# A change to a kernel

A Trainium2 kernel in raw Bass. Each change is traced through the code before it is run; then its result is given, and at the end why.

## The inputs

From the reference program:

~~~python
kernel_name = 'mk_seq_postln_d2_jaxref_r8_3fba18'
~~~

The reference program's inputs, by name, type and shape:

~~~text
L0_attn_x: float32 [16, 512, 128]
L0_attn_miu_x: float32 [1, 1, 128]
L0_attn_lambda_: float32 [5, 1, 1, 128]
L0_attn_A_lora: float32 [128, 160]
L0_attn_B_lora: float32 [5, 32, 128]
L0_attn_td_miu: float32 [1, 1, 128]
L0_attn_td_A: float32 [128, 64]
L0_attn_td_B: float32 [64, 128]
L0_attn_u: float32 [2, 64]
L0_attn_Wr: float32 [128, 128]
L0_attn_Wk: float32 [128, 128]
L0_attn_Wv: float32 [128, 128]
L0_attn_Wg: float32 [128, 128]
L0_attn_Wo: float32 [128, 128]
L0_attn_gn_gamma: float32 [128]
L0_attn_gn_beta: float32 [128]
L0_ffn_Wv: float32 [128, 128]
L0_ffn_bv: float32 [128]
L0_ffn_Wg: float32 [8, 128]
L0_ffn_bg: float32 [8]
L0_ffn_Wp: float32 [8, 8, 128]
L0_ffn_alpha: float32 []
L0_ffn_g_r: float32 [8]
L0_ffn_b_r: float32 [8]
L0_ffn_g_c: float32 [8]
L0_ffn_b_c: float32 [8]
L0_ffn_W1: float32 [8, 32, 128]
L0_ffn_b1: float32 [8, 32]
L0_ffn_W2: float32 [8, 128, 32]
L0_ffn_b2: float32 [8, 128]
L1_attn_W_z: float32 [128, 128]
L1_attn_b_z: float32 [128]
L1_attn_W_h: float32 [128, 128]
L1_attn_b_h: float32 [128]
L1_ffn_Wr: float32 [128, 8]
L1_ffn_br: float32 [8]
L1_ffn_W1: float32 [8, 128, 512]
L1_ffn_b1: float32 [8, 512]
L1_ffn_W2: float32 [8, 512, 128]
L1_ffn_b2: float32 [8, 128]
~~~

## The kernel

This version passes the check below. Parts that the changes do not touch are left out, as marked.

~~~python
from contextlib import ExitStack
import concourse.bass as bass
from concourse import mybir
ALU = mybir.AluOpType
ACT = mybir.ActivationFunctionType
F32 = mybir.dt.float32
F32R = mybir.dt.float32r
U32 = mybir.dt.uint32
AX_X = mybir.AxisListType.X
P = 128
T = 512
B = 16
SUB = T // P
HEADS, HS = 2, 64
RANK = 32
MIXES = 5
TD = 64
E0, INNER, PROTO = 8, 32, 8
E1, HID = 8, 512
CAP = B * T * 2 // E1
SLOTS = E1 * CAP
LEVELS = 6
TILE = 512
DEEP = 4
EPS = 1e-5
BIG = 1.0e30
FIELDS = [
# ... lines 28 to 37 left out
WIDTH = sum(w for _, w in FIELDS)
ROW = P + 2
KT = HID // P
EXPERT_WIDTH = 2 * HID + KT + 1
def build_network(nc, x_t, params, masks, experts, out):
    with ExitStack() as ctx:
        buffers = [ctx]
        def sb(name, shape, dt=F32):
            return buffers[-1].enter_context(nc.sbuf_tensor(name, shape, dt))
        def sems(text):
            return {n: ctx.enter_context(nc.semaphore(n)) for n in text.split()}
        slots_in = nc.dram_tensor("slots_in", [SLOTS, ROW], F32, kind="Internal").ap()
        parts = nc.dram_tensor("parts", [B * P * 2 * SUB, P], F32, kind="Internal").ap()
        par = sb("par", [P, WIDTH])
        col, at = {}, 0
        for name, w in FIELDS:
            col[name] = (at, w)
            at += w
        def p(name, lo=0, hi=None, parts=P):
            start, w = col[name]
            return par[0:parts, start + lo:start + (w if hi is None else hi)]
# ... lines 59 to 160 left out
        bank = {n: ctx.enter_context(nc.psum_tensor(n, [P, T], F32))
                for n in ("mix0", "mix1", "ffn0", "ffn1", "tail", "gru")}
        wkv_banks = ctx.enter_context(nc.psum_tensor("wkv_banks", [P, 2 * T], F32))
        wkv0, wkv1 = wkv_banks[:, 0:T], wkv_banks[:, T:2 * T]
        by_head = wkv_banks[:, :].rearrange("p (h n t) -> p h n t", h=HEADS, t=64)[:, :, 0:SUB, :]
        mix0, mix1 = bank["mix0"], bank["mix1"]
        ffn0, ffn1, tail, gru_bank = bank["ffn0"], bank["ffn1"], bank["tail"], bank["gru"]
        by_token = gru_bank[:, :].rearrange("p (c n) -> p c n", c=SUB)
        few = gru_bank[:, 0:SUB * E1]
        sem = sems(
            "passed params_in masks_in zeroed_slots zeroed_parts cleared alpha_tanh setup_dve setup_pe setup_done"
            " x_in_loaded dx_ready x_mixed_ready lora_ps lora_ready miu_ps mixed_part mixed_ready"
            " td_ps td_ready w_ps exp_w_ready decay_ready k_ps key_ready r_ps recep_ready v_ps value_ready g_ps g_read gate_ready"
            " x_res_loaded level_ps att_copied level_scaled off_ps off_ready key_t_ps key_rows_ready intra_ps"
            " kv_ps state_step state_ready y_ps gn_ms_ready gn_var_ready gn_rstd_ready gn_rows_ready gn_ps gn_out_ready"
# ... lines 176 to 188 left out
        def w1_of(half, s, m):
            return half[:, s, m * P:(m + 1) * P]
        def w2_of(half, s, k):
            return half[:, s, HID + k * P:HID + (k + 1) * P]
        def b1_of(s, m):
            return expert_par[:, s, 2 * HID + m:2 * HID + m + 1]
        def b2_of(s):
            return expert_par[:, s, 2 * HID + KT:2 * HID + KT + 1]
# ... lines 197 to 214 left out
        out_stored = (sem["out_stored0"], sem["out_stored1"])
        def past(eng, signal, value):
            if not (isinstance(value, int) and value <= 0):
                eng.wait_ge(signal, value)
        def turns(eng, count, turn, peeled=1):
            for n in range(peeled):
                turn(n, n == 0, False)
            with eng.Fori(peeled, count - 1) as n:
                turn(n, False, False)
            turn(count - 1, False, True)
        def experts_sp(sp):
            def weights(e, s):
                sp.dma_start(expert_par[:, s, :], experts[e]).then_inc(w_loaded[s], 16)
            def load(g, b):
                sp.dma_start(tile_in[:, b, :, :], slot_tiles_in[g]).then_inc(slots_loaded[b], 16)
# ... lines 230 to 234 left out
            def turn(pair, first, final):
                for u in range(tiles_turn):
                    g = pair * tiles_turn + u
                    if not (final and u >= tiles_turn - 2):
                        sp.wait_ge(sem["slot_t_ready"], g + 1)
                        load(g + 2, u % 2)
                    if u == 1 and not first:
                        sp.wait_ge(sem["down_t_ready"], g - 1)
                        weights(pair * 2 + 1, 1)
                    if u == tiles_per + 1 and not final:
                        sp.wait_ge(sem["down_t_ready"], g - 1)
                        weights(pair * 2 + 2, 0)
            turns(sp, E1 // 2, turn)
        def experts_pe(pe):
            mm = pe.matmul
            def transpose_tile(g, b):
                past(pe, sem["slot_t_ready"], g - 1)
                pe.wait_ge(slots_loaded[b], (g - b) * 8 + 16)
                for r in range(SUB):
                    last = pe.transpose(turn_banks[b][:, r * P:(r + 1) * P], tile_in[:, b, r, 0:P], p("ident"))
                last.then_inc(sem["slot_t_ps"], 1)
            def down(g, b, s):
                pe.wait_ge(sem["act_split_ready"], g * KT + KT)
                past(pe, sem["down_t_ready"], g)
                for k in range(KT):
                    mm(down_bank[:, :], w2_of(w_high, s, k), act_high[:, b, k, :], start=(k == 0), stop=False)
                    mm(down_bank[:, :], w2_of(w_high, s, k), act_low[:, b, k, :], start=False, stop=False)
                    last = mm(down_bank[:, :], w2_of(w_low, s, k), act_high[:, b, k, :], start=False, stop=(k == KT - 1))
                last.then_inc(sem["down_ps"], 1)
            def turn_back(g, b):
                pe.wait_ge(sem["down_t_ready"], g + 1)
                past(pe, sem["exp_out_ready"], g)
                for r in range(SUB):
                    last = pe.transpose(back_bank[:, r * P:(r + 1) * P], down_t[:, b, r * P:(r + 1) * P], p("ident"))
                last.then_inc(sem["out_rows_ps"], 1)
            pe.wait_ge(sem["gate_ready"], B)
            pe.wait_ge(sem["x1_ready"], B)
            pe.wait_ge(sem["x2_ready"], B)
            pe.wait_ge(sem["normed_ready"], B)
            pe.wait_ge(sem["rank_ps"], B)
            pe.wait_ge(sem["slots_ready"], B)
            transpose_tile(0, 0)
            def turn(pair, first, final):
                for u in range(tiles_turn):
                    g, b, s = pair * tiles_turn + u, u % 2, u // tiles_per
                    if u % tiles_per == 0:
                        pe.wait_ge(sem["w_split_ready"], pair * 2 + s + 1)
                    pe.wait_ge(sem["slot_t_ready"], g + 1)
                    for m in range(KT):
                        past(pe, sem["act_ready"], (g - 1) * KT + m + 1)
                        mm(up_banks[m][:, :], w1_of(w_high, s, m), tile_high[:, b, :], start=True, stop=False)
                        mm(up_banks[m][:, :], w1_of(w_high, s, m), tile_low[:, b, :], start=False, stop=False)
                        mm(up_banks[m][:, :], w1_of(w_low, s, m), tile_high[:, b, :], start=False, stop=True).then_inc(sem["up_ps"], 1)
                    if not (final and u == tiles_turn - 1):
                        transpose_tile(g + 1, 1 - b)
                    if not (first and u <= 1):
                        turn_back(g - 2, b)
                    if not (first and u == 0):
                        down(g - 1, 1 - b, (u - 1) // tiles_per % 2)
            turns(pe, E1 // 2, turn)
            final_tile = E1 * tiles_per - 1
            turn_back(final_tile - 1, 0)
            down(final_tile, 1, 1)
            turn_back(final_tile, 1)
        def experts_act(act):
            def high(g, b, m):
                act.wait_ge(sem["act_ready"], g * KT + m + 1)
                nc.scalar.copy(act_high[:, b, m, :], act_h[:, b, m, :]).then_inc(sem["act_high_ready"], 1)
            def add_bias(g, b, s):
                act.wait_ge(sem["down_ps"], g + 1)
                past(act, sem["out_rows_ps"], g - 1)
                nc.scalar.activation(down_t[:, b, :], down_bank[:, :], ACT.Identity, bias=b2_of(s)).then_inc(sem["down_t_ready"], 1)
            def weights_high(expert, s, loads):
                act.wait_ge(w_loaded[s], 16 * loads)
                past(act, sem["down_ps"], (expert - 1) * tiles_per)
                nc.scalar.copy(w_high[:, s, :], expert_par[:, s, 0:2 * HID]).then_inc(sem["w_high_ready"], 1)
            def turn(pair, first, final):
                for u in range(tiles_turn):
                    g, b, s = pair * tiles_turn + u, u % 2, u // tiles_per
                    for m in range(KT):
                        act.wait_ge(sem["up_ps"], g * KT + m + 1)
                        if m == 0:
                            past(act, sem["down_ps"], g - 1)
                        nc.scalar.activation(act_h[:, b, m, :], up_banks[m][:, :], ACT.Gelu, bias=b1_of(s, m)).then_inc(sem["act_ready"], 1)
                        if m >= 1:
                            high(g, b, m - 1)
                    high(g, b, KT - 1)
                    if not (first and u == 0):
                        add_bias(g - 1, 1 - b, (u - 1) // tiles_per % 2)
                    if u == 2:
                        weights_high(pair * 2 + 1, 1, pair + 1)
                    if u == tiles_per + 2 and not final:
                        weights_high(pair * 2 + 2, 0, pair + 2)
# ... lines 328 to 332 left out
            def take_tile(g, b, place):
                dve.wait_ge(sem["slot_t_ps"], g + 1)
                past(dve, sem["up_ps"], (g - 1) * KT)
                v.tensor_copy(tile_high[:, b, :], turn_banks[b][:, :]).then_inc(sem["tile_high_ready"], 1)
                past(dve, exp_stored[b], (g - b) * 32 - 192)
                v.tensor_copy(tile_dest[:, place, :], tile_in[:, b, :, P])
                v.tensor_copy(tile_gate[:, place, :], tile_in[:, b, :, P + 1])
                dve.wait_ge(sem["tile_high_ready"], g + 1)
                v.tensor_tensor(tile_low[:, b, :], turn_banks[b][:, :], tile_high[:, b, :], ALU.subtract).then_inc(sem["slot_t_ready"], 1)
            def low(g, b, m):
                dve.wait_ge(sem["act_high_ready"], g * KT + m + 1)
                v.tensor_tensor(act_low[:, b, m, :], act_h[:, b, m, :], act_high[:, b, m, :], ALU.subtract).then_inc(sem["act_split_ready"], 1)
            def weights_low(expert, s):
                dve.wait_ge(sem["w_high_ready"], expert + 1)
                v.tensor_tensor(w_low[:, s, :], expert_par[:, s, 0:2 * HID], w_high[:, s, :], ALU.subtract).then_inc(sem["w_split_ready"], 1)
            def gated_rows(g, b, place):
                dve.wait_ge(sem["out_rows_ps"], g + 1)
                past(dve, exp_stored[b], (g - b) * 32)
                gates = tile_gate[:, place, :].unsqueeze(2).to_broadcast([P, SUB, P])
                v.tensor_tensor(tile_out[:, b, :, :], back_bank[:, :].rearrange("p (r c) -> p r c", r=SUB), gates,
                                ALU.mult).then_inc(sem["exp_out_ready"], 1)
            def turn(pair, first, final):
                for u in range(tiles_turn):
                    g, b = pair * tiles_turn + u, u % 2
                    low(g, b, 0)
                    low(g, b, 1)
                    if not (final and u == tiles_turn - 1):
                        take_tile(g + 1, 1 - b, (u + 1) % tiles_turn)
                    if not (first and u <= 1):
                        gated_rows(g - 2, b, (u - 2) % tiles_turn)
                    low(g, b, 2)
                    low(g, b, 3)
                    if u == 2:
                        weights_low(pair * 2 + 1, 1)
                    if u == tiles_per + 2 and not final:
                        weights_low(pair * 2 + 2, 0)
# ... lines 369 to 374 left out
        def experts_pool(pool):
            pool.wait_ge(sem["zeroed_parts"], 16 * B)
            def turn(pair, first, final):
                for u in range(tiles_turn):
                    g, b = pair * tiles_turn + u, u % 2
                    pool.wait_ge(sem["exp_out_ready"], g + 1)
                    pool.sem_inc(sem["passed"], 1)
                    for r in range(SUB):
                        nc.gpsimd.indirect_dma_start(
                            parts, bass.IndirectOffsetOnAxis(ap=tile_dest[:, u, r:r + 1], axis=0), tile_out[:, b, r, :], None,
                            bounds_check=B * P * 2 * SUB - 1, oob_is_err=False).then_inc(exp_stored[b], 16)
            turns(pool, E1 // 2, turn)
        def last_sp(sp):
            for s in range(2):
                sp.wait_ge(exp_stored[s], 64 * (E1 * tiles_per // 2))
            def turn(quad, first, final):
                for n in range(DEEP):
                    row = quad * DEEP + n
                    past(sp, sem["pair_sum_ready"], row - DEEP + 1)
                    sp.dma_start(part_in[:, n, :, :].rearrange("p k n -> p (k n)"), parts_rows[row]).then_inc(parts_loaded[n], 16)
            turns(sp, B // DEEP, turn)
        def last_pool(pool):
            def sum_pair(row, n):
                s = n % 2
                pool.wait_ge(parts_loaded[n], (row - n) * (16 // DEEP) + 16)
                past(pool, sem["comb_ready"], row - 1)
                nc.gpsimd.tensor_tensor(pair_sum[:, s, :], part_in[:, n, 0, :], part_in[:, n, 1, :], ALU.add).then_inc(sem["pair_sum_ready"], 1)
            sum_pair(0, 0)
            def turn(quad, first, final):
                for n in range(DEEP):
                    row = quad * DEEP + n
                    if not (final and n == DEEP - 1):
                        sum_pair(row + 1, (n + 1) % DEEP)
                    pool.wait_ge(sem["last_var_ready"], row + 1)
                    nc.gpsimd.tensor_tensor(last_rstd[:, n, :], last_var[:, n, :], powers[:, 0, 0:SUB], ALU.pow).then_inc(sem["last_rstd_ready"], 1)
            turns(pool, B // DEEP, turn)
        def last_dve(dve):
            v = nc.vector
            def statistics(row, n):
                dve.wait_ge(sem["pair_sum_ready"], row + 1)
                past(dve, sem["y_out_ready"], row - DEEP + 1)
                kept = x3_kept[:, row, :, :] if isinstance(row, int) else x3_kept[:, bass.ds(row, 1), :, :]
                kept = kept.rearrange("p c n -> p (c n)") if isinstance(row, int) else kept.rearrange("p o c n -> p (o c n)")
                v.tensor_tensor(y_rows[:, n, :, :].rearrange("p c n -> p (c n)"), pair_sum[:, n % 2, :], kept, ALU.add).then_inc(sem["comb_ready"], 1)
                dve.wait_ge(sem["comb_ready"], row + 1)
# ... lines 420 to 427 left out
                dve.wait_ge(sem["mean_ready"], row + 1)
                v.tensor_scalar(last_var[:, n, :], mean_var[:, n, :, 1], EPS, None, ALU.add).then_inc(sem["last_var_ready"], 1)
            def shifts(row, n):
                dve.wait_ge(sem["last_rstd_ready"], row + 1)
                v.scalar_tensor_tensor(shift[:, n, :], mean_var[:, n, :, 0], -1.0, last_rstd[:, n, :], ALU.mult, ALU.mult).then_inc(sem["shift_ready"], 1)
            def turn(quad, first, final):
                for n in range(DEEP):
                    row = quad * DEEP + n
                    statistics(row, n)
                    if not (first and n == 0):
                        shifts(row - 1, (n - 1) % DEEP)
            turns(dve, B // DEEP, turn)
            shifts(B - 1, DEEP - 1)
        def last_act(act):
            def turn(quad, first, final):
                for n in range(DEEP):
                    row, s = quad * DEEP + n, n % 2
                    act.wait_ge(sem["shift_ready"], row + 1)
                    past(act, out_stored[s], (quad * 2 + n // 2) * 16)
                    for c in range(SUB):
                        ins = nc.scalar.activation(y_out[:, s, c, :], y_rows[:, n, c, :], ACT.Identity,
                                                   scale=last_rstd[:, n, c:c + 1], bias=shift[:, n, c:c + 1])
                    ins.then_inc(sem["y_out_ready"], 1)
                    act.wait_ge(sem["y_out_ready"], row + 1)
                    act.dma_start(out[row].rearrange("(c p) n -> p c n", p=P), y_out[:, s, :, :]).then_inc(out_stored[s], 16)
# ... lines 453 to 456 left out
        ROUTER_STEPS = 9
        ROUTE_STEPS = 5
        PICK_STEPS = 12
        T_SQ, T_VAR, T_ROWS, T_GATED, T_O, T_VAR1, T_X1 = 12, 13, 18, 19, 20, 21, 21
        MIX, WKV, FFN, GRU, PICK = range(5)
        SP_ORDER = (
            (MIX, 0, 0), (WKV, 7, 1), (MIX, 2, 0),
        )
        PE_ORDER = (
            (WKV, 0, 1), (FFN, 11, 3), (WKV, 18, 2), (WKV, 1, 1), (MIX, 2, 0), (FFN, 12, 3), (WKV, 2, 1),
            (MIX, 3, 0), (WKV, 20, 2), (WKV, 3, 1), (FFN, 13, 3), (MIX, 4, 0), (GRU, 0, 3), (GRU, 1, 3),
            (WKV, 21, 2), (WKV, 4, 1), (MIX, 5, 0), (WKV, 5, 1), (FFN, 0, 2), (FFN, 1, 2), (MIX, 6, 0),
            (WKV, 6, 1), (GRU, 4, 3), (FFN, 3, 2), (MIX, 7, 0), (WKV, 7, 1), (MIX, 8, 0), (WKV, 8, 1),
            (WKV, 9, 1), (GRU, 6, 3), (FFN, 5, 2), (WKV, 10, 1), (MIX, 9, 0), (MIX, 11, 0), (MIX, 13, 0),
            (GRU, 9, 3), (FFN, 9, 2), (FFN, 10, 2), (MIX, 16, 0),
        )
        ACT_ORDER = (
            (FFN, 11, 3), (WKV, 19, 2), (MIX, 2, 0), (WKV, 20, 2), (GRU, 0, 3), (GRU, 1, 3), (WKV, 21, 2),
            (FFN, 0, 2), (FFN, 1, 2), (GRU, 4, 3), (WKV, 7, 1), (FFN, 4, 2), (WKV, 8, 1), (GRU, 6, 3),
            (FFN, 6, 2), (MIX, 8, 0), (MIX, 10, 0), (WKV, 12, 1), (MIX, 12, 0), (PICK, 1, 3), (MIX, 13, 0),
            (MIX, 14, 0), (FFN, 9, 2), (MIX, 16, 0),
        )
        DVE_ORDER = (
            (MIX, 0, 0), (WKV, 0, 1), (MIX, 1, 0), (WKV, 18, 2), (WKV, 1, 1), (GRU, 12, 4), (FFN, 12, 3),
            (WKV, 19, 2), (WKV, 2, 1), (MIX, 3, 0), (MIX, 20, 1), (WKV, 3, 1), (FFN, 13, 3), (MIX, 4, 0),
            (WKV, 21, 2), (WKV, 4, 1), (GRU, 1, 3), (MIX, 5, 0), (GRU, 2, 3), (WKV, 5, 1), (GRU, 3, 3),
            (FFN, 1, 2), (MIX, 6, 0), (WKV, 6, 1), (GRU, 5, 3), (FFN, 2, 2), (MIX, 7, 0), (WKV, 7, 1),
            (WKV, 9, 1), (FFN, 4, 2), (GRU, 7, 3), (FFN, 6, 2), (PICK, 0, 3), (FFN, 8, 2), (GRU, 11, 3),
            (WKV, 13, 1), (FFN, 10, 2), (FFN, 11, 2),
        )
        POOL_ORDER = (
            (WKV, 21, 2), (MIX, 4, 0), (GRU, 16, 4), (GRU, 5, 3), (FFN, 2, 2), (MIX, 5, 0), (FFN, 5, 2),
            (GRU, 10, 3), (MIX, 6, 0), (MIX, 7, 0), (MIX, 8, 0), (WKV, 13, 1), (FFN, 12, 2),
        )
        FILL = 5
        def picked(j):
            return slice(1, 2) if isinstance(j, int) and j == B - 1 else slice(0, 1) if isinstance(j, int) and j < 0 else slice(0, 2)
        def pipeline(eng, stages, order):
            def turn(i):
                for stage, step, lag in order:
                    row = i - lag
                    if not isinstance(i, int) or -(stage == PICK) <= row < B:
                        stages[stage](step, row)
            for i in range(FILL):
                turn(i)
            with eng.Fori(FILL, B) as i:
                turn(i)
            for i in range(B, B + FILL - 1):
                turn(i)
        @block.sync
        def _(sp):
            sp.dma_start(par[:, :], params).then_inc(sem["params_in"], 16)
            sp.dma_start(mask[:, :, :], masks).then_inc(sem["masks_in"], 16)
            empty_slots = slots_in.rearrange("(n p r) c -> n p r c", p=P, r=16)
            def mix(step, j):
                if step == 0:
                    sp.wait_ge(sem["mixed_ready"], MIXES * j)
                    sp.dma_start(x_in[:, 1:T + 1], x_t[j]).then_inc(sem["x_in_loaded"], 16)
                if step == 2:
                    sp.wait_ge(sem["cleared"], 2)
                    sp.dma_start(parts_rows[j], no_output[:, :]).then_inc(sem["zeroed_parts"], 16)
                    if isinstance(j, int) and j < 2:
                        half = SLOTS // (P * 16) // 2
                        for n in range(j * half, (j + 1) * half):
                            sp.dma_start(empty_slots[n], empty_slot[:, :].unsqueeze(1).to_broadcast([P, 16, ROW])).then_inc(sem["zeroed_slots"], 16)
            def wkv(step, j):
                if step == 7:
                    sp.wait_ge(sem["o_ps"], j)
                    sp.dma_start(x_res[:, :], x_t[j]).then_inc(sem["x_res_loaded"], 16)
            def ffn(step, j):
                pass
            def gru(step, j):
                pass
            pipeline(sp, (mix, wkv, ffn, gru), SP_ORDER)
            experts_sp(sp)
            last_sp(sp)
        @block.tensor
        def _(pe):
            mm = pe.matmul
            def columns(ps, width, src, rhs):
                for c in range(SUB):
                    last = mm(ps[:, c * width:(c + 1) * width], src[:, c * P:(c + 1) * P], rhs, start=True, stop=True)
                return last
            def broadcast(ps, stat, width):
                w = P // width
                for c in range(SUB):
                    for h in range(width):
                        lhs = stat[:, c * width + h:c * width + h + 1].to_broadcast([P, w])
                        last = mm(ps[h * w:(h + 1) * w, c * P:(c + 1) * P], lhs, p("ident"), start=True, stop=True)
                return last
            pe.wait_ge(sem["params_in"], 16)
            mm(mix0[:, 0:P], p("wo"), p("centre"), start=True, stop=True)
            mm(mix0[:, P:2 * P], p("fv_raw"), p("centre"), start=True, stop=False)
            mm(mix0[:, P:2 * P], p("ident"), p("centre"), start=False, stop=True)
            for n in range(2):
                mm(mix0[:, (2 + n) * P:(3 + n) * P], p("f_w2", n * P, (n + 1) * P), p("centre"), start=True, stop=True)
            mm(mix1[0:3 * E0, 0:P], p("f_b2"), p("centre"), start=True, stop=True)
            mm(mix1[:, 2 * P:2 * P + E1], p("centre"), p("e_router"), start=True, stop=True)
            mm(mix1[:, P:P + 1], p("centre"), p("f_bv"), start=True, stop=True).then_inc(sem["setup_pe"], 1)
            def mix(step, j):
                if step == 2:
                    pe.wait_ge(sem["g_read"], 2 * j)
                    pe.wait_ge(sem["value_ready"], j)
                    pe.wait_ge(sem["x_mixed_ready"], j + 1)
                    mm(mix0[:, :], p("lora_a", 0, P), x_mixed[:, :], start=True, stop=True)
                    mm(mix1[:, :], lora_a4[:, :], x_mixed[:, :], start=True, stop=True).then_inc(sem["lora_ps"], 1)
                if 3 <= step <= 7:
                    f = step - 3
                    ps = (mix0, mix1)[f % 2]
                    if f == 0:
                        pe.wait_ge(sem["lora_ready"], 2 * j + 2)
                    if f >= 2:
                        pe.wait_ge(sem["mixed_part"], MIXES * j + f - 1)
                    if f < 4:
                        lhs, rhs = lora_bz[:, f, :], lora[:, :]
                    else:
                        lhs, rhs = p("lora_b4"), lora4[:, :]
                    mm(ps[:, :], lhs, rhs, start=True, stop=True).then_inc(sem["miu_ps"], 1)
                if step == 8:
                    pe.wait_ge(sem["mixed_part"], MIXES * j + 5)
                    pe.wait_ge(sem["mixed_ready"], MIXES * j + 1)
                    mm(mix0[:, :], td_a2[:, :], mixed[:, 0, :], start=True, stop=True).then_inc(sem["td_ps"], 1)
                if step == 9:
                    pe.wait_ge(sem["td_ready"], j + 1)
                    mm(mix0[:, :], p("td_b"), td_hid[:, :], start=True, stop=True).then_inc(sem["w_ps"], 1)
                    pe.wait_ge(sem["mixed_ready"], MIXES * j + 2)
                    mm(mix1[:, :], p("wk"), mixed[:, 1, :], start=True, stop=True).then_inc(sem["k_ps"], 1)
                if step == 11:
                    pe.wait_ge(sem["exp_w_ready"], j + 1)
                    pe.wait_ge(sem["mixed_ready"], MIXES * j + 4)
                    mm(mix0[:, :], p("wr"), mixed[:, 3, :], start=True, stop=True).then_inc(sem["r_ps"], 1)
                if step == 13:
                    pe.wait_ge(sem["key_ready"], j + 1)
                    for c in range(SUB):
                        last = mm(mix1[:, c * P:(c + 1) * P], mixed[:, 2, c * P:(c + 1) * P], c_wv[:, :], start=True, stop=True)
                    last.then_inc(sem["v_ps"], 1)
                if step == 16:
                    pe.wait_ge(sem["recep_ready"], 2 * j + 2)
                    pe.wait_ge(sem["mixed_ready"], MIXES * j + 5)
                    mm(mix0[:, :], p("wg"), mixed[:, 4, :], start=True, stop=True).then_inc(sem["g_ps"], 1)
            def wkv(step, j):
                if step <= LEVELS:
                    right = recep_u if step == 0 else recep
                    if step == 0:
                        pe.wait_ge(sem["key_ready"], j + 1)
                        pe.wait_ge(sem["recep_ready"], 2 * j + 2)
                        pe.wait_ge(sem["state_ready"], j)
                    elif step == 1:
                        pe.wait_ge(sem["att_copied"], (LEVELS + 1) * j + 1)
                    else:
                        pe.wait_ge(sem["att_copied"], (LEVELS + 1) * j + step)
                        pe.wait_ge(sem["level_scaled"], (LEVELS + 1) * j + step - 1)
                    pe.sem_inc(sem["passed"], 1)
                    for c in range(SUB):
                        for h in range(HEADS):
                            for q in range(2):
                                tok = slice(c * P + q * 64, c * P + q * 64 + 64)
                                last = mm(by_head[q * 64:q * 64 + 64, h, c, :], key[h * 64:h * 64 + 64, tok],
                                          right[h * 64:h * 64 + 64, tok], start=True, stop=True)
                    last.then_inc(sem["level_ps"], 1)
# ... lines 617 to 625 left out
                if step == 8:
                    pe.wait_ge(sem["off_ready"], j + 1)
                    pe.wait_ge(sem["level_scaled"], (LEVELS + 1) * (j + 1))
                    for c in range(SUB - 1):
                        last = pe.transpose(wkv0[:, c * P:(c + 1) * P], key[:, c * P:(c + 1) * P], p("ident"))
                    last.then_inc(sem["key_t_ps"], 1)
                    pe.wait_ge(sem["value_ready"], j + 1)
                    pe.wait_ge(sem["x1_ready"], j)
                    pe.sem_inc(sem["passed"], 1)
                    for c in range(SUB):
                        for h in range(HEADS):
                            lane = slice(h * 64, h * 64 + 64)
                            out_lane = slice(c * P + h * 64, c * P + h * 64 + 64)
                            mm(tail[0:64, out_lane], att[0:64, h, c, :], value[0:64, c, lane], start=(c == 0 and h == 0), stop=False, skip_group_check=True)
                            mm(tail[64:P, out_lane], att[64:P, h, c, :], value[64:P, c, lane], start=(c == 0 and h == 0), stop=False, skip_group_check=True)
                    for c in range(SUB):
                        for h in range(HEADS):
# ... lines 643 to 657 left out
                if step == T_ROWS:
                    pe.wait_ge(sem["gn_rows_ready"], j + 1)
                    for c in range(SUB):
                        last = pe.transpose(tail[:, c * P:(c + 1) * P], gn_rows[:, c * P:(c + 1) * P], p("ident"))
                    last.then_inc(sem["gn_ps"], 1)
                if step == T_O:
# ... lines 664 to 671 left out
                if step == T_X1:
                    pe.wait_ge(sem["x1_rows_ready"], j + 1)
                    for c in range(SUB):
                        last = pe.transpose(tail[:, c * P:(c + 1) * P], x1_rows[:, c * P:(c + 1) * P], p("ident"))
                    last.then_inc(sem["x1_ps"], 1)
            def ffn(step, j):
                if step == 0:
                    pe.wait_ge(sem["x2_ready"], j)
                    pe.wait_ge(sem["x1_ready"], j + 1)
                    mm(ffn0[:, :], p("fv"), x1[:, :], start=True, stop=True).then_inc(sem["val_ps"], 1)
                if step == 1:
                    pe.wait_ge(sem["val_ready"], j + 1)
                    w = E0 * (1 + PROTO)
                    columns(ffn1, w, val, p("f_router")).then_inc(sem["router_ps"], 1)
                if step in (3, 5):
                    n = (step - 3) // 2
# ... lines 688 to 690 left out
                if step == 9:
                    pe.wait_ge(sem["expert_w_ready"], 4 * j + 4)
                    for c in range(SUB):
                        last = pe.transpose(ffn1[0:3 * E0, c * P:(c + 1) * P], expert_w3[:, c, :], p("ident"))
                    last.then_inc(sem["wt_ps"], 1)
                if step == 10:
                    pe.wait_ge(sem["h_read"], 4 * j + 4)
                    pe.wait_ge(sem["wt_ready"], j + 1)
                    for n, ps in enumerate((ffn0, ffn1)):
                        mm(ps[:, :], spread_exact[n], expert_wt[:, :],
                           start=True, stop=True).then_inc(sem["spread_ps"], 1)
                if step == 11:
                    pe.wait_ge(sem["hid_ready"], 2 * j + 2)
                    mm(ffn0[:, :], c_fv, x1[:, :], start=True, stop=False)
                    mm(ffn0[:, :], c_b2[:, :], expert_wt[:, :], start=False, stop=False)
                    mm(ffn0[:, :], c_w2[0], hid[:, 0, :], start=False, stop=False)
                    mm(ffn0[:, :], c_w2[1], hid[:, 1, :], start=False, stop=True).then_inc(sem["delta_ps"], 1)
                if step == 12:
                    pe.wait_ge(sem["ln2_sq_ready"], j + 1)
                    columns(ffn1, 1, ffn_sq, p("mean_col", 0, 1)).then_inc(sem["ln2_var_ps"], 1)
                if step == 13:
                    pe.wait_ge(sem["ln2_cen_ready"], j + 1)
                    pe.wait_ge(sem["ln2_rstd_ready"], j + 1)
                    broadcast(ffn0, ln2_rstd, 1).then_inc(sem["ln2_bc_ps"], 1)
            def gru(step, j):
                if step == 0:
                    pe.wait_ge(sem["x2_ready"], j + 1)
                    pe.wait_ge(sem["slots_ready"], j)
                    mm(gru_bank[:, :], p("wz"), x2[:, :], start=True, stop=True).then_inc(sem["z_ps"], 1)
                if step == 1:
                    pe.wait_ge(sem["z_read"], j + 1)
                    mm(gru_bank[:, :], p("wh"), x2[:, :], start=True, stop=True).then_inc(sem["t_ps"], 1)
                if step == 4:
                    pe.wait_ge(sem["t_read"], 2 * j + 2)
                    pe.wait_ge(sem["gru_y_ready"], j + 1)
                    for c in range(SUB):
                        last = mm(by_token[:, c, :], gru_y[:, c * P:(c + 1) * P], c_route[:, 0:P], start=True, stop=True)
                    last.then_inc(sem["g_out_ps"], 1)
                if step == 6:
                    pe.wait_ge(sem["normed_ready"], j + 1)
                    columns(few, E1, gru_y, c_route[:, P:P + E1]).then_inc(sem["logits_ps"], 1)
                if step == 9:
                    pe.wait_ge(sem["chosen_ready"], j + 2)
                    past(pe, sem["seen_ready"], j)
                    picks = chosen[:, 1, :, :].rearrange("p c e -> p (c e)")
                    mm(few, p("upper"), picks, start=True, stop=False)
                    for c in range(1, SUB):
                        mm(few[:, c * E1:], p("ones"), picks[:, 0:(SUB - c) * E1], start=False, stop=False)
                    mm(few, p("ones"), seen[:, :].unsqueeze(1).to_broadcast([P, SUB, E1]),
                       start=False, stop=True).then_inc(sem["rank_ps"], 1)
            pipeline(pe, (mix, wkv, ffn, gru), PE_ORDER)
            experts_pe(pe)
        @block.scalar
        def _(act):
            def f(out, in_, func, **kw):
                return nc.scalar.activation(out, in_, func, **kw)
            act.wait_ge(sem["params_in"], 16)
            f(sig_alpha, p("alpha"), ACT.Tanh, scale=0.5).then_inc(sem["alpha_tanh"], 1)
            def mix(step, j):
                if step == 2:
                    act.wait_ge(sem["lora_ps"], j + 1)
                    f(lora[:, :], mix0[:, :], ACT.Tanh).then_inc(sem["lora_ready"], 1)
                    f(lora4[:, :], mix1[:, :], ACT.Tanh).then_inc(sem["lora_ready"], 1)
                if step == 8:
                    act.wait_ge(sem["td_ps"], j + 1)
                    f(td_hid[:, :], mix0[:, :], ACT.Tanh).then_inc(sem["td_ready"], 1)
                if step == 10:
                    act.wait_ge(sem["w_ps"], j + 1)
                    f(exp_w[:, :], mix0[:, :], ACT.Exp, bias=p("td_miu")).then_inc(sem["exp_w_ready"], 1)
                    act.wait_ge(sem["exp_w_ready"], j + 1)
                    act.wait_ge(sem["level_scaled"], (LEVELS + 1) * j)
                    f(decay[:, :], exp_w[:, :], ACT.Exp, scale=-1.0).then_inc(sem["decay_ready"], 1)
                if step == 12:
                    act.wait_ge(sem["k_ps"], j + 1)
                    act.wait_ge(sem["y_ps"], j)
                    f(key[:, :], mix1[:, :], ACT.Copy).then_inc(sem["key_ready"], 1)
                if step == 13:
                    act.wait_ge(sem["r_ps"], j + 1)
                    f(recep[:, :], mix0[:, :], ACT.Copy).then_inc(sem["recep_ready"], 1)
                    f(recep_u[:, :], mix0[:, :], ACT.Identity, scale=p("bonus")).then_inc(sem["recep_ready"], 1)
                if step == 14:
                    act.wait_ge(sem["v_ps"], j + 1)
                    f(value[:, :, :].rearrange("p c n -> p (c n)"), mix1[:, :], ACT.Copy).then_inc(sem["value_ready"], 1)
                if step == 16:
                    act.wait_ge(sem["g_ps"], j + 1)
                    act.wait_ge(sem["gate_ready"], j)
                    f(tanh_g[:, :], mix0[:, :], ACT.Tanh, scale=0.5).then_inc(sem["g_read"], 1)
                    f(lin_g[:, :], mix0[:, :], ACT.Copy).then_inc(sem["g_read"], 1)
            def wkv(step, j):
                if step == 7:
                    act.wait_ge(sem["off_ps"], j + 1)
# ... lines 782 to 798 left out
                if step == T_X1:
                    act.wait_ge(sem["x1_ps"], j + 1)
                    act.wait_ge(sem["delta_ps"], j)
                    f(x1[:, :], tail[:, :], ACT.Copy).then_inc(sem["x1_ready"], 1)
            def ffn(step, j):
                if step == 0:
                    act.wait_ge(sem["val_ps"], j + 1)
                    f(val[:, :], ffn0[:, :], ACT.Identity, bias=p("f_bv")).then_inc(sem["val_ready"], 1)
                if step == 1:
                    act.wait_ge(sem["router_step"], ROUTER_STEPS * j + 1)
                    routed = ffn1[:, 0:SUB * E0 * (1 + PROTO)].rearrange("p (c w) -> p c w", c=SUB)
                    f(proto_sq[:, :, :], routed[:, :, E0:], ACT.Square).then_inc(sem["proto_sq_ready"], 1)
                if step in (4, 6):
# ... lines 812 to 815 left out
                if step == 9:
                    act.wait_ge(sem["wt_ps"], j + 1)
                    f(expert_wt[:, :], ffn1[0:3 * E0, :], ACT.Copy).then_inc(sem["wt_ready"], 1)
                if step == 11:
                    act.wait_ge(sem["delta_ps"], j + 1)
                    f(ffn_sq[:, :], ffn0[:, :], ACT.Square, bias=c_bv).then_inc(sem["ln2_sq_ready"], 1)
                    f(ffn_cen[:, :], ffn0[:, :], ACT.Identity, bias=c_bv).then_inc(sem["ln2_cen_ready"], 1)
            def gru(step, j):
                if step == 0:
                    act.wait_ge(sem["z_ps"], j + 1)
                    f(tanh_z[:, :], gru_bank[:, :], ACT.Tanh, scale=0.5, bias=half_bz).then_inc(sem["z_read"], 1)
                if step == 1:
                    act.wait_ge(sem["t_ps"], j + 1)
                    f(tanh_t[:, :], gru_bank[:, :], ACT.Tanh, scale=0.5, bias=half_bh).then_inc(sem["t_read"], 1)
                    f(lin_t[:, :], gru_bank[:, :], ACT.Identity, scale=2.0, bias=double_bh).then_inc(sem["t_read"], 1)
                    act.wait_ge(sem["z_read"], j + 1)
                    f(keep_z[:, :], tanh_z[:, :], ACT.Copy, scale=-0.5, bias=0.5).then_inc(sem["keep_ready"], 1)
# ... lines 833 to 847 left out
            def pick(step, j):
                if step == 1:
                    act.wait_ge(sem["gap_ready"], j + 2)
                    if not isinstance(j, int) or j >= 0:
                        act.wait_ge(sem["expert_w_ready"], 4 * j + 4)
                    past(act, sem["slots_ready"], j)
                    half = picked(j)
                    f(lead[:, half, :], gap[:, half, :], ACT.Tanh, scale=0.5).then_inc(sem["lead_ready"], 1)
# ... lines 856 to 860 left out
        def _(dve):
            v = nc.vector
            tt, ts, stt = v.tensor_tensor, v.tensor_scalar, v.scalar_tensor_tensor
            def linker(signal, base):
                count = [0]
                def link(ins):
                    count[0] += 1
                    ins.then_inc(signal, 1)
                    dve.wait_ge(signal, base + count[0])
                return link, count
            setup, _ = linker(sem["setup_dve"], 0)
# ... lines 872 to 915 left out
            v.memset(small[:, 9:10], 0.0).then_inc(sem["setup_done"], 1)
            def mix(step, j):
                if step == 0:
                    dve.wait_ge(sem["x_in_loaded"], 16 * (j + 1))
# ... lines 920 to 923 left out
                if 3 <= step <= 7:
                    f = step - 3
                    dve.wait_ge(sem["miu_ps"], MIXES * j + f + 1)
                    if f == 0:
                        dve.wait_ge(sem["g_ps"], j)
                    stt(mixed[:, f, :], (mix0, mix1)[f % 2][:, :], p("lam", f, f + 1), dx[:, :], ALU.add, ALU.mult).then_inc(sem["mixed_part"], 1)
                if step == 20:
                    dve.wait_ge(sem["g_read"], 2 * j + 2)
                    dve.wait_ge(sem["gated_ready"], j)
                    stt(gate[:, :], tanh_g[:, :], 1.0, lin_g[:, :], ALU.add, ALU.mult).then_inc(sem["gate_ready"], 1)
            def scale_level(j, level):
# ... lines 935 to 955 left out
                tt(k, k, right, ALU.mult).then_inc(sem["level_scaled"], 1)
            def wkv(step, j):
                if step <= LEVELS:
                    dve.wait_ge(sem["level_ps"], (LEVELS + 1) * j + step + 1)
# ... lines 960 to 988 left out
                if step == T_VAR:
                    dve.wait_ge(sem["gn_ms_ready"], j + 1)
                    ts(gn_var[:, :], gn_ms[:, :], 4 * EPS * HEADS, None, ALU.add).then_inc(sem["gn_var_ready"], 1)
                if step == T_ROWS:
                    dve.wait_ge(sem["gn_rstd_ready"], j + 1)
# ... lines 994 to 999 left out
                if step == T_VAR1:
                    dve.wait_ge(sem["ln1_ms_ready"], j + 1)
                    ts(ln1_var[:, :], ln1_ms[:, :], EPS, None, ALU.add).then_inc(sem["ln1_var_ready"], 1)
                if step == T_X1:
                    dve.wait_ge(sem["ln1_rstd_ready"], j + 1)
                    rstd = ln1_rstd[:, :].unsqueeze(2).to_broadcast([P, SUB, P])
                    tt(x1_rows[:, :].rearrange("p (c n) -> p c n", c=SUB), tail[:, :].rearrange("p (c n) -> p c n", c=SUB), rstd, ALU.mult).then_inc(sem["x1_rows_ready"], 1)
            def ffn(step, j):
                if step == 1:
                    dve.wait_ge(sem["router_ps"], j + 1)
# ... lines 1010 to 1012 left out
                if step == 2:
                    link, _ = linker(sem["router_step"], j * ROUTER_STEPS + 1)
                    dve.wait_ge(sem["proto_sq_ready"], j + 1)
                    link(v.tensor_reduce(norm_sq[:, :, :], proto_sq[:, :, :].rearrange("p c (e q) -> p c e q", q=PROTO), AX_X, ALU.add))
                    ts(rc_sq[:, 1, :, :], norm_sq[:, :, :], 1.0 / PROTO, None, ALU.mult).then_inc(sem["norm_sq_ready"], 1)
                if step == 4:
                    link, _ = linker(sem["router_step"], j * ROUTER_STEPS + 2)
# ... lines 1020 to 1025 left out
                    link(v.tensor_reduce(rc_sum[:, :], rc_sq[:, :, :, :].rearrange("p k c e -> p (k c) e"), AX_X, ALU.add))
                    ts(rc_sum[:, :], rc_sum[:, :], E0 * EPS, None, ALU.add).then_inc(sem["rc_sq_ready"], 1)
                if step == 6:
                    link, _ = linker(sem["router_step"], j * ROUTER_STEPS + 6)
# ... lines 1030 to 1051 left out
                if step in (10, 11):
                    n = step - 10
                    dve.wait_ge(sem["silu_ready"], 2 * j + 2)
                    dve.wait_ge(sem["spread_ps"], 2 * j + n + 1)
                    tt(hid[:, n, :], tanh_h[:, n, :], (ffn0, ffn1)[n][:, :], ALU.mult).then_inc(sem["hid_ready"], 1)
                if step == 12:
                    dve.wait_ge(sem["ln2_var_ps"], j + 1)
                    ts(ln2_var[:, :], ffn1[:, 0:SUB], EPS, None, ALU.add).then_inc(sem["ln2_var_ready"], 1)
                if step == 13:
                    dve.wait_ge(sem["ln2_bc_ps"], j + 1)
                    dve.wait_ge(sem["gru_y_ready"], j)
                    tt(x2[:, :], ffn_cen[:, :], ffn0[:, :], ALU.mult).then_inc(sem["x2_ready"], 1)
            def gru(step, j):
                if step == 1:
                    dve.wait_ge(sem["t_read"], 2 * j + 2)
# ... lines 1067 to 1076 left out
                    dve.wait_ge(sem["logits_ps"], j)
                    stt(gru_y[:, :], hidden[:, :], 0.25, x2[:, :], ALU.mult, ALU.add).then_inc(sem["gru_y_ready"], 1)
                if step == 5:
                    dve.wait_ge(sem["ln3_ms_ready"], SUB * j + SUB)
                    ts(ln3_var[:, :], ln3_ms[:, :], EPS, None, ALU.add).then_inc(sem["ln3_var_ready"], 1)
                if step == 7:
                    dve.wait_ge(sem["ln3_rstd_ready"], j + 1)
                    dve.wait_ge(sem["logits_ps"], j + 1)
                    tt(logits[:, :, :], few.rearrange("p (c e) -> p c e", c=SUB), ln3_rstd[:, :].unsqueeze(2).to_broadcast([P, SUB, E1]), ALU.mult).then_inc(sem["route_step"], 1)
                    dve.wait_ge(sem["route_step"], ROUTE_STEPS * j + 1)
# ... lines 1087 to 1090 left out
                    link, _ = linker(sem["route_step"], j * ROUTE_STEPS + 1)
# ... lines 1092 to 1122 left out
                    def flat(x):
                        return x[:, half, :, :].rearrange("p r c e -> p (r c) e")
                    def row(x):
                        return x[:, half, :].rearrange("p r c -> p (r c)")
# ... lines 1127 to 1145 left out
        def _(pool):
            g = nc.gpsimd
            pool.wait_ge(sem["setup_done"], 1)
            def power(out, in_, which, n):
                return g.tensor_tensor(out, in_, powers[:, which, 0:n], ALU.pow)
            def mix(step, j):
                if 4 <= step <= 8:
                    f = step - 4
                    pool.wait_ge(sem["mixed_part"], MIXES * j + f + 1)
                    g.tensor_tensor(mixed[:, f, :], mixed[:, f, :], x_in[:, 1:T + 1], ALU.add).then_inc(sem["mixed_ready"], 1)
            def wkv(step, j):
                if step == T_VAR:
                    pool.wait_ge(sem["gn_var_ready"], j + 1)
                    power(gn_rstd[:, :], gn_var[:, :], 0, SUB * HEADS).then_inc(sem["gn_rstd_ready"], 1)
                if step == T_VAR1:
                    pool.wait_ge(sem["ln1_var_ready"], j + 1)
                    power(ln1_rstd[:, :], ln1_var[:, :], 0, SUB).then_inc(sem["ln1_rstd_ready"], 1)
            def ffn(step, j):
                if step == 2:
                    pool.wait_ge(sem["norm_sq_ready"], j + 1)
                    power(rc[:, 1, :, :].rearrange("p c e -> p (c e)"), rc_sq[:, 1, :, :].rearrange("p c e -> p (c e)"), 1,
                          SUB * E0).then_inc(sem["norm_ready"], 1)
                if step == 5:
                    pool.wait_ge(sem["rc_sq_ready"], j + 1)
                    power(rc_rstd[:, :], rc_sum[:, :], 0, 2 * SUB).then_inc(sem["rc_rstd_ready"], 1)
                if step == 12:
                    pool.wait_ge(sem["ln2_var_ready"], j + 1)
                    power(ln2_rstd[:, :], ln2_var[:, :], 0, SUB).then_inc(sem["ln2_rstd_ready"], 1)
            def gru(step, j):
                if step == 5:
                    pool.wait_ge(sem["ln3_var_ready"], j + 1)
                    power(ln3_rstd[:, :], ln3_var[:, :], 0, SUB).then_inc(sem["ln3_rstd_ready"], 1)
                if step == 10:
                    pool.wait_ge(sem["scattered"], 16 * 2 * SUB * j)
                    pool.wait_ge(sem["dest_ready"], 2 * j)
                    g.tensor_tensor(x3_rows[:, :, :, P], dest[:, :, :], no_output[:, 0:2 * SUB].rearrange("p (n c) -> p n c", n=2), ALU.add).then_inc(sem["dest_ready"], 1)
                    pool.wait_ge(sem["dest_ready"], 2 * j + 1)
                    g.tensor_tensor(dest[:, :, :], dest[:, :, :], dest_step[:, :, :], ALU.add).then_inc(sem["dest_ready"], 1)
                if step == 16:
                    if isinstance(j, int) and j == 0:
                        pool.wait_ge(sem["zeroed_slots"], 16 * (SLOTS // (P * 16)))
                    pool.wait_ge(sem["slots_ready"], j + 1)
                    pool.wait_ge(sem["normed_ready"], j + 1)
                    pool.wait_ge(sem["rows_ready"], 2 * j + 1)
                    pool.wait_ge(sem["gate_col_ready"], 2 * j + 2)
                    pool.wait_ge(sem["dest_ready"], 2 * j + 1)
                    pool.sem_inc(sem["passed"], 1)
                    for c in range(SUB):
                        for n in range(2):
                            g.indirect_dma_start(
                                slots_in, bass.IndirectOffsetOnAxis(ap=slot_scatter[:, n * SUB + c:n * SUB + c + 1], axis=0),
                                x3_rows[:, n, c, :], None, bounds_check=SLOTS - 1, oob_is_err=False).then_inc(sem["scattered"], 16)
            pipeline(pool, (mix, wkv, ffn, gru), POOL_ORDER)
            experts_pool(pool)
            last_pool(pool)
def pack_params(a):
    import numpy as np
    def put(rows, width):
        full = np.zeros((P, width), np.float32)
        full[:rows.shape[0]] = rows
        return full
    def column(x):
        return np.asarray(x).reshape(-1, P).T
    def row(x):
        return np.broadcast_to(np.asarray(x).reshape(1, -1), (P, np.asarray(x).size))
# ... lines 1211 to 1213 left out
    before = (np.arange(P)[:, None] < np.arange(P)[None, :]).astype(np.float32)
# ... lines 1215 to 1218 left out
    fields = {
# ... lines 1220 to 1222 left out
        "descend": row(np.tile(np.arange(E0, 0, -1), SUB).astype(np.float32)),
        "dest_base": (np.arange(P)[:, None] * (2 * SUB) + np.arange(2 * SUB)[None, :]).astype(np.float32),
        "slot_base": row(np.tile(np.arange(E1) * CAP, SUB).astype(np.float32)),
# ... lines 1226 to 1232 left out
        "f_w2": np.asarray(a["L0_ffn_W2"]).transpose(1, 0, 2).reshape(P, 2 * P), "f_b2": np.tile(np.asarray(a["L0_ffn_b2"]).T, (1, 3)), "low_rows": low_rows,
# ... lines 1234 to 1243 left out
def pack_experts(a):
    import numpy as np
    w1 = np.asarray(a["L1_ffn_W1"])
    w2 = np.asarray(a["L1_ffn_W2"]).reshape(E1, KT, P, P).transpose(0, 2, 1, 3).reshape(E1, P, HID)
    b1 = np.asarray(a["L1_ffn_b1"]).reshape(E1, KT, P).transpose(0, 2, 1)
    b2 = np.asarray(a["L1_ffn_b2"])[:, :, None]
    return np.ascontiguousarray(np.concatenate([w1, w2, b1, b2], axis=2))
def level_masks():
    import numpy as np
    src = (np.arange(P) % 64)[:, None]
    dst = np.arange(64)[None, :]
    found = [src == dst]
    for level in range(LEVELS):
        b = 1 << level
        found.append((src // (2 * b) == dst // (2 * b)) & (src % (2 * b) < b) & (dst % (2 * b) >= b))
    return np.ascontiguousarray(np.stack(found, axis=1).astype(np.uint32))
def kernel(**inputs):
# ... lines 1261 to 1270 left out
    args = [nc.dram_tensor(n, a.shape, mybir.dt.from_np(a.dtype), kind="ExternalInput").ap() for n, a in arrays.items()]
    args.append(nc.dram_tensor("out_0_dram", (B, T, P), F32, kind="ExternalOutput").ap())
# ... lines 1273 to 1276 left out
~~~

## The check

Each version is built for the chip and then run in the instruction-level simulator with its race detector on. The run must end, and the outputs must be finite and agree with the reference within bounds. A version can fail by a data race, a semaphore race, a deadlock, NaN or inf, wrong values, a read of memory that it has not written, or a refusal by the build. The simulator fills memory that was never written with NaN and refuses most reads of bytes that still belong to an earlier tile. The race detector takes semaphore waits and drains, with what follows from them, as order. Queue order serves between TensorE's matmuls and transposes, except in the row-tile case below; on another engine it does not order a compute instruction's write after an earlier compute instruction's read, whatever the distance. It also counts as data races, when nothing orders them, two engines on one PSUM bank and 32-partition quadrant, reads included; two matmuls from different row tiles of one tiling mode into one bank and quadrant; and two Pool instructions in which different Q7 cores both read or both write the same 16 partitions, the cores being counted from each operand's start partition. A wait on an engine's compute instruction covers its earlier compute instructions. Most reads of SBUF or PSUM bytes last written under another tensor's name are refused, padding included.

## Change 1, to the kernel above

~~~diff
--- before.py
+++ after.py
@@ -491,11 +491,13 @@
         FILL = 5
         def picked(j):
             return slice(1, 2) if isinstance(j, int) and j == B - 1 else slice(0, 1) if isinstance(j, int) and j < 0 else slice(0, 2)
-        def pipeline(eng, stages, order):
+        def pipeline(eng, stages, order, idle=None):
             def turn(i):
                 for stage, step, lag in order:
                     row = i - lag
                     if not isinstance(i, int) or -(stage == PICK) <= row < B:
+                        if idle and isinstance(i, int) and i > B:
+                            idle(stage)
                         stages[stage](step, row)
             for i in range(FILL):
                 turn(i)
@@ -544,6 +546,9 @@
                         lhs = stat[:, c * width + h:c * width + h + 1].to_broadcast([P, w])
                         last = mm(ps[h * w:(h + 1) * w, c * P:(c + 1) * P], lhs, p("ident"), start=True, stop=True)
                 return last
+            def warm(bank, lo, count):
+                for _ in range(count):
+                    mm(bank[:, lo:], p("ident"), par[:, lo:512], start=True, stop=True)
             pe.wait_ge(sem["params_in"], 16)
             mm(mix0[:, 0:P], p("wo"), p("centre"), start=True, stop=True)
             mm(mix0[:, P:2 * P], p("fv_raw"), p("centre"), start=True, stop=False)
@@ -583,6 +588,7 @@
                     mm(mix1[:, :], p("wk"), mixed[:, 1, :], start=True, stop=True).then_inc(sem["k_ps"], 1)
                 if step == 11:
                     pe.wait_ge(sem["exp_w_ready"], j + 1)
+                    warm(mix0, 0, 2)
                     pe.wait_ge(sem["mixed_ready"], MIXES * j + 4)
                     mm(mix0[:, :], p("wr"), mixed[:, 3, :], start=True, stop=True).then_inc(sem["r_ps"], 1)
                 if step == 13:
@@ -730,6 +736,9 @@
                     pe.wait_ge(sem["normed_ready"], j + 1)
                     columns(few, E1, gru_y, c_route[:, P:P + E1]).then_inc(sem["logits_ps"], 1)
                 if step == 9:
+                    if not (isinstance(j, int) and j == B - 1):
+                        pe.wait_ge(sem["rc_sq_ready"], j + 2)
+                        warm(ffn1, 0, 2)
                     pe.wait_ge(sem["chosen_ready"], j + 2)
                     past(pe, sem["seen_ready"], j)
                     picks = chosen[:, 1, :, :].rearrange("p c e -> p (c e)")
@@ -738,7 +747,10 @@
                         mm(few[:, c * E1:], p("ones"), picks[:, 0:(SUB - c) * E1], start=False, stop=False)
                     mm(few, p("ones"), seen[:, :].unsqueeze(1).to_broadcast([P, SUB, E1]),
                        start=False, stop=True).then_inc(sem["rank_ps"], 1)
-            pipeline(pe, (mix, wkv, ffn, gru), PE_ORDER)
+            def idle(stage):
+                pe.wait_ge(sem["g_read"], 2 * B)
+                warm(mix0, 256, 1)
+            pipeline(pe, (mix, wkv, ffn, gru), PE_ORDER, idle)
             experts_pe(pe)
         @block.scalar
         def _(act):
~~~

### Trace

1. The hunks in diff order.
- `pipeline` gains `idle=None` and calls `idle(stage)` before a stage step when `i` is a Python int above B = 16.
- `warm(bank, lo, count)` issues `count` matmuls of `p("ident")` with `par[:, lo:512]` into `bank[:, lo:]`.
- PE `mix` step 11 puts `warm(mix0, 0, 2)` between the `exp_w_ready` and `mixed_ready` waits.
- PE `gru` step 9, except at int j = 15, waits `rc_sq_ready >= j + 2` and runs `warm(ffn1, 0, 2)`.
- The PE call passes an `idle` that waits `g_read >= 32` and warms `mix0[:, 256:512]` once.

2. Operand legality. The output is [128, 512] fp32, one whole bank of 2048 bytes, or [128, 256] for lo = 256. The moving operand `par[:, 0:512]` has 512 columns, or 256, which matches. The Trainium skill caps one matmul at 512 columns in one bank. Stationary is the 128x128 fp32 identity, the same dtype as `par`. Is WIDTH at least 512? `wo`, `centre`, `fv_raw`, `ident` are used as 128 columns each and `f_w2` is 256, so the sum is at least 768. The slice stays inside.

3. Who writes `par`? `sp.dma_start(par[:, :], params)` fills all columns and PE waits `params_in >= 16` before anything. `put` pads with zeros. Could a setup instruction of DVE rewrite a field? Those lines are left out (872 to 915). In any case the first warm comes after `exp_w_ready >= 1`, which rests on row 0's `mixed_part`, a DVE instruction behind the setup in its queue; a wait on a DVE instruction covers its earlier ones. The results are thrown away, so a changed field would not matter. The sums are one entry plus zeros, finite for finite parameters.

4. `mix` step 11, row j. Who still uses mix0? The f = 0, 2, 4 products were read by DVE; step 8 already waited `mixed_part >= 5j + 5`. The td product was read by ACT into `td_hid`; step 9 waited `td_ready >= j + 1`. The w product is read by `f(exp_w[:, :], mix0[:, :], ...)`, whose own increment is `exp_w_ready`. With j = 0 the value is 1, with j = 7 it is 8, with j = 15 it is 16. The `decay` activation reads SBUF, not mix0. So no reader of the bank is open.

5. After the warms, `mm(mix0[:, :], p("wr"), ..., start=True, stop=True)` overwrites the whole bank. `start=True` clears the bits and overwrites, so no warm value survives. TensorE against TensorE is in order, and all are full-array tiles. The `r_ps` increment sits on the later matmul. Nothing stale reaches `recep`.

6. `gru` step 9: the wait. With lag 3, j = i - 3, so j + 1 = i - 2 is the FFN lag-2 row of the same trip. First trip i = 3: j = 0, `rc_sq_ready >= 2`, rows 0 and 1. Middle i = 10: j = 7, wait 9, rows 0 to 8. Last used i = 17: j = 14, wait 16, all sixteen rows. At i = 18, j = 15 the wait would be 17, never reached; `isinstance(j, int) and j == B - 1` skips it. In the Fori, i runs 5 to 15, so j is at most 12. One increment per row comes from DVE step 4, so the count agrees.

7. Could this wait close a cycle? DVE reaches (FFN, 4, 2) after (WKV, 9, 1) and (WKV, 7, 1), whose PE producers stand before (GRU, 9, 3) in PE_ORDER. FFN 4 needs `norm_ready` from Pool (FFN, 2, 2), which sits behind (WKV, 21, 2), (MIX, 4, 0), (GRU, 16, 4), (GRU, 5, 3). Those need PE WKV 20, MIX 3 and products of GRU 4, all earlier on PE. ACT's (FFN, 1, 2)-type Square is early in its order, and its input comes from PE (FFN, 1, 2). The next line already waits `chosen_ready >= j + 2`; the DVE (PICK, 0, 3) stands behind (FFN, 4, 2), though the body of pick is partly left out. No printed producer stands behind the new wait.

8. ffn1 readers for row j + 1. The router product goes to ffn1 in step 1. DVE reads it in step 1, then ACT's `f(proto_sq[:, :, :], routed[:, :, E0:], ACT.Square)`. DVE step 2 waits `proto_sq_ready`, and step 4 comes later on DVE, so `rc_sq_ready` covers both the Square and any DVE read up to there. Does DVE step 6 read ffn1 later? Lines 1030 to 1051 are left out; the printed steps move on through `rc_sum` and `rc_rstd` in SBUF, so nothing printed reads the bank after that.

9. Could steps 3 and 5 place the hidden products in ffn1, to be overwritten by the warm? Lines 688 to 690 are left out. Step 9 transposes into `ffn1[0:3 * E0, ...]` after only `expert_w_ready >= 4j + 4`, while step 10 first waits `h_read >= 4j + 4` before touching ffn0 and ffn1. With a hidden product in ffn1 the `h_read` wait would likely stand already at step 9. The printed waits therefore suggest hidden products in ffn0 alone, and ffn1 likely holds nothing live at (GRU, 9, 3), which stands immediately before (FFN, 9, 2).

10. Older use of ffn1: row j's variance columns, read by DVE step 12 with lag 3. DVE (FFN, 12, 3) stands before (FFN, 4, 2), so the same wait covers it. After the warm, step 9 transposes write partitions 0 to 23 and ACT reads only those; step 10 then rewrites the whole bank with start=True. For the last rows `columns(ffn1, 1, ...)` writes columns 0 to 3, the only ones read. The `few` accumulation group lives in gru_bank, and the warms precede its first matmul, so its bits are untouched.

11. `idle`, drain trips i = 17, 18, 19. FILL = 5 gives i = 16 to 19. `g_read >= 32` is met by ACT's two reads at row 15, (MIX, 16, 0) on trip 15, two increments per row; that step depends on PE (MIX, 16, 0) of trip 15, long issued. Both final ACT reads of mix0 are covered, and the last DVE read of mix0 (mixed_part 80) was waited at row 15's step 8.

12. Does a drain step keep something in mix0? Trips above 16 run only lags 2 and 3: WKV 18, 20, 21, FFN and GRU. The printed ones use tail, ffn0, ffn1 and gru_bank. In steady trips they are interleaved with MIX 2 to 16 that hold mix0 live, as (WKV, 20, 2) between (MIX, 3, 0) and (WKV, 3, 1), so a left-out line could hardly own mix0. The idle warm in front of an open chain is on another bank.

13. Handover to the experts. The idle warms precede `experts_pe` in the PE queue. If mix0 serves as a turn or up bank, its readers there wait on `slot_t_ps` or `up_ps`, raised by later PE matmuls, which cover earlier ones. So no reader overlaps a warm.

14. Weighing. The riskiest new access is the ffn1 warm; it is closed by `pe.wait_ge(sem["rc_sq_ready"], j + 2)` as far as printed lines show, with residual doubt about the left-out step 6 and steps 3 and 5. The mix0 warms are closed by `exp_w_ready` and `g_read`. No printed fault stands, so a pass is forecast.

Verdict before the run: it passes the check (chance of passing: 90 in 100).

### Result

The version passed the check. It also gave the right result on a Trainium2 chip.

## Why change 1 passed

A near version failed with a data race:

~~~text
PsumBankConflict: PSUM bank conflict (core 0): PE WRITE(gru) and the earlier DVE READ(gru) both use PSUM bank 5, partitions 0-31, and nothing orders them: the earlier instruction is DVE instruction #236 and engine PE is only synchronized with DVE instructions through #234.
Prior Instruction I-5218 : DVE TensorTensor wait:S[logits_ps]>=1 out=[dt.float32@logits_set:[[32, 128], [1, 32]]] in=[dt.float32@gru_set:[[512, 128], [1, 32]], dt.float32@ln3_rstd_set:[[4, 128], [1, 4], [0, 8]]] op=AluOpType.mult  update:S[route_step]++1
[cut]
~~~

From that version to this one:

~~~diff
--- before.py
+++ after.py
@@ -737,5 +737,7 @@
                     columns(few, E1, gru_y, c_route[:, P:P + E1]).then_inc(sem["logits_ps"], 1)
                 if step == 9:
-                    warm(gru_bank, P, 3)
+                    if not (isinstance(j, int) and j == B - 1):
+                        pe.wait_ge(sem["rc_sq_ready"], j + 2)
+                        warm(ffn1, 0, 2)
                     pe.wait_ge(sem["chosen_ready"], j + 2)
                     past(pe, sem["seen_ready"], j)
~~~

The easiest place to break was the filler matmul in PE `gru` step 9. It writes a bank that another engine may still be reading, and it stands before `pe.wait_ge(sem["chosen_ready"], j + 2)`. The near version put `warm(gru_bank, P, 3)` there. Its message names a PE write to `gru` against the DVE read that makes `logits`, in one bank, partitions 0-31. The read covers columns 0 to 31 and the warm starts at column 128, so no bytes are shared. The deciding rule, in the message and the PSUM page, is that two engines may not use one bank and quadrant unordered. PE had only waited on DVE through #234, before reader #236.

The new version writes `ffn1` instead, after `pe.wait_ge(sem["rc_sq_ready"], j + 2)`. That increment comes from DVE `ffn` step 4. It covers the earlier DVE reads of `ffn1`, and through `proto_sq_ready`, awaited in DVE step 2, ACT's Square read. The next printed writer, step 9, comes later in PE order. The wait needs at most 16 at j = 14 and is skipped at j = 15, where 17 would never arrive.

The `mix0` warms are held by `exp_w_ready`, raised by the activation that reads the bank, and by `g_read` at 32, raised by ACT's last two reads.

The trace in hindsight. The forecast was right. Steps 6 and 8 decided it: the count of `rc_sq_ready` and the readers it covers; step 11 does the same for `g_read`. Step 12 is right in "Trips above 16 run only lags 2 and 3": lags 0 and 1 give rows of 16 or more there, which `row < B` rejects. Step 11 is false in counting trip 19: the largest lag in PE_ORDER is 3, which gives row 16 there, so no PE step runs and `idle` is called only in trips 17 and 18; this does no harm. Step 7 holds in "products of GRU 4, all earlier on PE": (GRU, 4, 3) is before (GRU, 9, 3). Steps 2 to 6 recount correctly. Steps 8, 9, 12 and 13 leaned on left-out lines (DVE step 6, PE steps 3 and 5, the expert banks); the pass settles for the simulator that nothing unordered or live was hit there.

To carry over. When filler matmuls are added to keep TensorE busy, check that a wait before them covers every other engine's last read anywhere in that bank and quadrant, even at disjoint columns, and that the wait's count is still reachable in the last trip.
